# A change to a kernel

A Trainium2 kernel in raw Bass for eight cores. Each change is traced through the code before it is run; then its result is given, and at the end why.

## The inputs

From the reference program:

~~~python
kernel_name = 'mk_adaln_d1_jaxref_r8_4d2b70'
~~~

The reference program's inputs, by name, type and shape, before any split over the cores:

~~~text
L0_attn_x: float32 [8, 512, 128]
L0_attn_Wqkv: float32 [384, 128]
L0_attn_Wg: float32 [16, 128]
L0_attn_bg: float32 [16]
L0_attn_Wb: float32 [16, 128]
L0_attn_bb: float32 [16]
L0_attn_Wout: float32 [128, 128]
L0_ffn_norm1_w: float32 [128]
L0_ffn_norm2_w: float32 [128]
L0_ffn_wq: float32 [128, 128]
L0_ffn_wk: float32 [128, 128]
L0_ffn_wv: float32 [128, 128]
L0_ffn_wo: float32 [128, 128]
L0_ffn_router_w: float32 [128, 8]
L0_ffn_sh_gate: float32 [128, 256]
L0_ffn_sh_up: float32 [128, 256]
L0_ffn_sh_down: float32 [256, 128]
L0_ffn_e_gate: float32 [8, 128, 256]
L0_ffn_e_up: float32 [8, 128, 256]
L0_ffn_e_down: float32 [8, 256, 128]
L0_c: float32 [8, 128]
L0_wmod: float32 [128, 768]
~~~

## The kernel

This version passes the check below. Parts that the changes do not touch are left out, as marked.

~~~python
from contextlib import ExitStack
import concourse.bass as bass
from concourse import mybir
F32 = mybir.dt.float32
BF16 = mybir.dt.bfloat16
F32R = mybir.dt.float32r
ALU = mybir.AluOpType
ACT = mybir.ActivationFunctionType
AX = mybir.AxisListType.X
AXY = mybir.AxisListType.XY
P = 128
def adaln_block(nc, x, c, wmod, w_in, w_out, biases, w_attn, w_rout, norms, w_experts, out):
    T, D = x.shape
    H = (w_in.shape[1] - 3 * D) // 2
    DH = D // H
    NT = T // P
    E = w_rout.shape[1]
    FF = w_experts.shape[2] // 3
    NF = FF // P
    NE = E + 1
    LN_EPS, RMS_EPS, L2_EPS = 1e-5, 1e-6, 1e-12
    SCALE = float(DH) ** -0.5
    assert D == P and NT * P == T
    NSEG = P // H
    L = T // NSEG
    C = DH
    N = L // C
    R = 2 * DH
    HALF = N // 2
    WARM_START = 10
    WARM_H = 4
    WARM_SCORES = 1
    WARM_NORM = 4
    DIAGONALS_AT = 5
    KK_NEAR = 2
    WARM_KK = 2
    FACTORS_AFTER = (0, 0, 1, 1, 2, 1, 1, 2)
    assert sum(FACTORS_AFTER) == C
    NO = 4
    QPART = (0, 0, 0, 1, 1, 2)
    KPART = (0, 1, 2, 0, 1, 0)
    ROWS = DH * len(QPART)
    MROWS = 3
    NP = H // 2
    HT, TPH = T // 2, NT // 2
    NU = 2 * TPH
    PLACED = 3
    GP = 3
    GC = DH + 1
    NM = NE * NF
    LAG = 8
    NGU = 4
    FIRST_WEIGHED = (4, 7)
    WPARTS = 2
    rows_dram = nc.dram_tensor("score_rows", [2, NP - PLACED, 2, DH, len(QPART), T], BF16, kind="Internal").ap()
    comb_dram = nc.dram_tensor("combine_rows", [2, TPH * E, P], F32, kind="Internal").ap()
    top = ExitStack()
    with top:
        def sem(name):
            return top.enter_context(nc.semaphore(name))
        def sb(name, shape, dt=F32, stack=top):
            return stack.enter_context(nc.sbuf_tensor(name, shape, dt))
        psum = top.enter_context(nc.psum_tensor("psum", [P, 8, 512], F32))
        def bank(i):
            return psum[:, i, :]
        x_tok = sb("x_tok", [P, NT, D])
        rows = sb("rows", [P, 4, D])
        ident = sb("ident", [P, P])
# ... lines 69 to 76 left out
        w_in_sb = sb("w_in_sb", [P, 3 * D + 2 * H])
        w_out_sb = sb("w_out_sb", [P, D])
        w_attn_sb = sb("w_attn_sb", [P, 4, D])
        w_rout_sb = sb("w_rout_sb", [P, E])
        norm_w = sb("norm_w", [P, 2])
        place = sb("place", [P, 2, 3, PLACED, P], BF16)
        ones_rows = sb("ones_rows", [P, 1])
        v_ext = sb("v_ext", [P, NT, H, 32])
        rank = sb("rank", [P, TPH, E])
        mpad = sb("mpad", [P, 2, TPH, P], BF16)
        gather = sb("gather", [P, GP, 2, GC])
        oT = sb("oT", [P, T])
        gb_col = sb("gb_col", [P, 1])
        s_x = sem("x_loaded")
        s_w = sem("attention1_weights_loaded")
        s_c = sem("condition_loaded")
        s_wf = sem("ffn_weights_loaded")
        s_we = [sem(f"expert_weights_loaded{i}") for i in range(2)]
        s_const = sem("pool_constants")
        s_ident = sem("identity")
        s_silu = sem("condition_silu")
        s_wide = sem("condition_wide")
        s_mod = sem("modulation_products")
        s_rows = sem("modulation_rows")
        s_gates = sem("modulation_guarded")
        s_cols = sem("modulation_columns")
        s_stats = sem("ln_statistics")
        s_var = sem("ln_variances")
        s_rstd = sem("roots")
        s_xn = sem("x_normalised")
        s_xnT = sem("x_transposed")
        s_hT = sem("h_modulated")
        s_proj = sem("projected")
        s_qkv_act = sem("projection_out_act")
# ... lines 111 to 161 left out
        s_vch = sem("vector_chain")
# ... lines 163 to 165 left out
        with ExitStack() as gdn:
            def gb(name, shape, dt=F32):
                return sb(name, shape, dt, gdn)
# ... lines 169 to 177 left out
            PPS = sum(N * (C - j) * R for j in range(C))
# ... lines 179 to 205 left out
            TB = C * HALF * R * DH
# ... lines 207 to 211 left out
            SS, SD = (NSEG - 1) * DH * DH, (NSEG - 1) * D
# ... lines 213 to 219 left out
            PAIRS, NEAR = pairs_at[C - 1], pairs_at[KK_NEAR]
            kkp = tb1[:, TB - DH * PAIRS:TB].rearrange("p (d c) -> p d c", d=DH)
            kn_psum = bank(0).rearrange("p (d n i) -> p d n i", d=DH, i=C)
            def column(flat, j):
                return flat[:, pairs_at[j]:pairs_at[j + 1]].rearrange("p (n i) -> p n i", n=N)
# ... lines 225 to 236 left out
        def fb(name, shape, dt=F32):
            return sb(name, shape, dt, ffn)
# ... lines 239 to 254 left out
        NX = 4
# ... lines 256 to 258 left out
        after = ex[:, :, :, :].rearrange("p b k t -> p (b k t)")
        SL = max(NGU * HT, 2 * 2 * HT)
        sl = after[:, 0:NGU * HT].rearrange("p (b t) -> p b t", t=HT)
        cb = (cb_first, after[:, SL:SL + E * HT].rearrange("p (e t n) -> p e t n", e=E, n=P))
        NH = 32
# ... lines 264 to 329 left out
        s_wlo = sem("expert_weights_low")
        s_h2hi = sem("h2_high")
        s_h2lo = sem("h2_low")
        s_prod = sem("silu_times_up")
        s_wtd = [sem(f"expert_hidden_weighted{h}") for h in range(2)]
        s_wd = sem("down_weights_loaded")
        s_y0 = sem("residuals_added")
        s_dn = sem("expert_down")
        s_dT = sem("dT_out")
        s_fin = sem("block_out")
        s_st = sem("stored")
        s_normw = sem("norm_weights_scaled")
        NWA, NWF = 3, 3
        turns = [(h, p) for h in range(2) for p in range(NP)]
        NW = len(turns)
        groups = []
        for w, (h, p) in enumerate(turns):
            if p % GP == 0:
                groups.append([])
            groups[-1].append(w)
        group_of = [next(g for g, ws in enumerate(groups) if w in ws) for w in range(NW)]
        contexts_of = [1 + max(group_of[w] for w in range(NW) if turns[w][0] == h) for h in range(2)]
        TAIL = (("context_rows", 1, 4), ("output_projection", 3, 5), ("residual", 4, 5), ("rms", 5, 6),
                ("rms_root", 7, 6), ("rms_scale", 9, 7), ("h2_rows", 10, 10), ("h2_rest", 12, 12),
                ("logits", 12, 11), ("best_logit", 13, 11), ("find_first", 14, 11), ("second_logit", 15, 12),
# ... lines 355 to 357 left out
        LAST_SLOT = max(at for _, at, _ in TAIL)
        FIRST_TAIL = (NP + 2) * NU + 4
        def tail_at(h, slot):
            return [(kind, h, 0) for kind, *at in TAIL if at[h] == slot]
# ... lines 362 to 426 left out
        def released(u):
            reader, kind = readers[u[0]]
            until = order.index((kind, u[1], u[2])) + 1
            kinds = [k for r, k in readers.values() if r is reader]
            return reader, sum(s[0] in kinds for s in order[:until])
        def ring_bank(u):
            return bank(place_of[u] % 3)
        def tiles(h):
            return range(h * TPH, (h + 1) * TPH)
        def half_of(h):
            return slice(h * HT, (h + 1) * HT)
        def head(g):
            return slice(64 * g, 64 * (g + 1))
        block = top.enter_context(nc.Block())
        @block.sync
        def _(sp):
            sp.dma_start(x_tok[:, :, :], x.rearrange("(t p) d -> p t d", p=P)).then_inc(s_x, 16)
            sp.dma_start(w_in_sb[:, :], w_in).then_inc(s_w, 16)
            sp.dma_start(bias_sb[:, :], biases).then_inc(s_w, 16)
            sp.dma_start(w_out_sb[:, :], w_out).then_inc(s_w, 16)
            sp.dma_start(w_attn_sb[:, :, :], w_attn).then_inc(s_wf, 16)
            sp.dma_start(w_rout_sb[:, :], w_rout).then_inc(s_wf, 16)
            sp.dma_start(norm_w[:, :], norms).then_inc(s_wf, 16)
            sp.wait_ge(s_oT, 1)
            for e in range(2):
                sp.dma_start(w_raw[:, e, :], w_experts[:, e, 0:2 * FF]).then_inc(s_we[e], 16)
            def store(i, first, n, part, broadcast, ready, value):
                sp.wait_ge(ready, value)
                src = parts[PLACED * 2 * DH:P, i, part:part + 1, :] if broadcast else parts[PLACED * 2 * DH:P, i, part:part + n, :]
                if broadcast and n > 1:
                    src = src.broadcast_to([P - PLACED * 2 * DH, n, T])
                dst = rows_dram[i].rearrange("p g d r t -> (p g d) r t")
                sp.dma_start(dst[:, first:first + n, :], src).then_inc(s_stored[i], 16)
            store(0, 0, 3, 0, True, s_p1, 1)
            store(1, 5, 1, 0, True, s_p1, 2)
            store(0, 3, 2, 1, True, s_p2, 1)
            store(1, 3, 2, 0, False, s_p2, 2)
            store(0, 5, 1, 2, True, s_p3[0], 1)
            store(1, 0, 3, 0, False, s_p3[1], 1)
            sp.wait_ge(s_rows_set, 1)
            for i in range(2):
                sp.wait_ge(s_stored[i], 16 * 3)
                for g in range(2):
                    dst = (ks if i else qs)[64 * g:64 * g + ROWS, PLACED:NP, :]
                    sp.dma_start(dst, rows_dram[i, :, g].rearrange("p d r t -> (d r) p t")).then_inc(s_spread[i], 16)
            for e in range(2, NE):
                sp.wait_ge(s_wlo, WPARTS * (e - 1))
                sp.dma_start(w_raw[:, e % 2, :], w_experts[:, e, 0:2 * FF]).then_inc(s_we[e % 2], 16)
                if e == 2:
                    sp.dma_start(w_down[:, :, :], w_experts[:, :, 2 * FF:3 * FF]).then_inc(s_wd, 16)
            for h in range(2):
                sp.wait_ge(s_cmT, h + 1)
                sp.dma_start(comb_dram[h], combT[:, :]).then_inc(s_cst, 16)
                sp.wait_ge(s_cst, 16 * (h + 1))
                if h:
                    sp.wait_ge(s_pv, 2 * NW)
                spread = comb_dram[h].rearrange("(t e) n -> e t n", e=E)
                per = E // 4
                for e in range(E):
                    sp.dma_start(cb[h][:, e], spread[e].partition_broadcast(P)).then_inc(s_cld[h][e // per], 16)
            for tt in range(NT):
                sp.wait_ge(s_fin, tt + 1)
                sp.dma_start(out[tt * P:(tt + 1) * P, :], x_tok[:, tt, :]).then_inc(s_st, 16)
            sp.wait_ge(s_st, 16 * NT)
            sp.wait_ge(s_cst, 32)
        @block.gpsimd
        def _(pool):
            done = [0]
            def link(ins):
                done[0] += 1
                ins.then_inc(s_pch, 1)
                pool.wait_ge(s_pch, done[0])
            link(pool.memset(ident[:, :], 0.0))
            link(pool.affine_select(out=ident[:, :], in_=ident[:, :], compare_op=ALU.not_equal, fill=1.0, base=0,
                                    pattern=[[-1, P]], channel_multiplier=1))
            pool.sem_inc(s_ident, 1)
            pool.memset(eps_wide[:, 0, :], LN_EPS).then_inc(s_const, 1)
            pool.memset(eps_wide[:, 1, :], D * RMS_EPS).then_inc(s_const, 1)
# ... lines 505 to 508 left out
            def root(s_from, value, src, small, dst, s_to):
                n = dst.shape[1]
                pool.wait_ge(s_from, value)
                link(pool.tensor_tensor(above[:, 0:n], src, eps_wide[:, small, 0:n], ALU.add))
                pool.tensor_tensor(dst, above[:, 0:n], minus_half[:, 0:n], ALU.pow).then_inc(s_to, 1)
            root(s_var, NT, mv[:, :, 1], 0, rstd[:, :], s_rstd)
            link(pool.memset(head_mask[:, :], 1.0))
            link(pool.affine_select(out=head_mask[:, :], in_=head_mask[:, :], compare_op=ALU.is_ge, fill=0.0, base=0,
                                    pattern=[[-DH, H]], channel_multiplier=1))
            link(pool.affine_select(out=head_mask[:, :], in_=head_mask[:, :], compare_op=ALU.is_ge, fill=0.0, base=DH - 1,
                                    pattern=[[DH, H]], channel_multiplier=-1))
            link(pool.memset(gdiag[:, :, :, :], 0.0))
            link(pool.memset(sprod[:, 1:N, DH:R, :, DH:DH + 1], 0.0))
            link(pool.tensor_copy(rep[:, :, :, :], ident[:, :].rearrange("p (s h) -> p s h", s=NSEG).unsqueeze(3).broadcast_to([P, NSEG, H, DH])))
            pool.sem_inc(s_mask, 1)
            pool.wait_ge(s_gates, 1)
            pool.wait_ge(s_w, 16 * NWA)
            link(pool.tensor_tensor(w_out_sb[:, :], w_out_sb[:, :], rows[:, 0, :], ALU.mult))
            n3 = "p d (n i) -> p n i d"
            q4, k4 = (t[:, :, :].rearrange("p d (n i) -> p d n i", i=C) for t in (qn, kn))
            pool.wait_ge(s_decay, 1)
            pool.tensor_tensor(bdm[:, :, :, :], dm[:, :, :, :], gl[:, 1, :].rearrange("p (n i) -> p n i", i=C).unsqueeze(3).broadcast_to([P, N, C, C]), ALU.mult).then_inc(s_rhs, 1)
            diagonal = gdiag[:, :, :, :].rearrange("p n k r -> p n (k r)")[:, :, DH:DH * R:R + 1]
            pool.tensor_copy(diagonal, gm[:, :, C - 1:C].broadcast_to([P, N, DH])).then_inc(s_gdiag, 1)
            pool.wait_ge(s_kn, 1)
            pool.tensor_tensor(wz[:, :, :, DH:R], kn[:, :, :].rearrange(n3, i=C),
                               bgm[:, :, :].unsqueeze(3).broadcast_to([P, N, C, DH]), ALU.mult).then_inc(s_rhs, 1)
            pool.tensor_tensor(kd[:, :, :, :], kn[:, :, :].rearrange(n3, i=C),
                               dm[:, :, C - 1, :].unsqueeze(3).broadcast_to([P, N, C, DH]), ALU.mult).then_inc(s_kd, 1)
# ... lines 538 to 575 left out
            def split_maxima(w):
                pool.wait_ge(*released(("scores", w, NU - 1)))
                if w >= 2:
                    pool.wait_ge(s_ring, place_of[("maxima", w - 2, 0)] + 1)
                hi, mid, lo = (mpad[:, w % 2].rearrange("p t (g c) -> p t g c", g=2)[:, :, :, ROWS + i] for i in range(MROWS))
                m, a, b = negm[:, w % 2], mrest[:, w % 2, 0], mrest[:, w % 2, 1]
                link(pool.tensor_copy(hi, m))
                link(pool.tensor_tensor(a, m, hi, ALU.subtract))
                link(pool.tensor_copy(mid, a))
                pool.tensor_tensor(lo, a, mid, ALU.subtract).then_inc(s_mpart, 1)
            def maxima_beside(w):
                h, p = turns[w]
                pool.wait_ge(*released(("maxima", w, 0)))
                if p >= PLACED:
                    pool.wait_ge(s_spread[0], 32)
                pool.tensor_tensor(qs[:, p, half_of(h)], mrows[:, w % 2, :], qs[:, p, half_of(h)], ALU.add).then_inc(s_beside, 1)
            def weights_low(e, i):
                pool.wait_ge(s_whi, e + 1)
                piece = slice(i * 2 * FF // WPARTS, (i + 1) * 2 * FF // WPARTS)
                pool.tensor_tensor(w_lo[:, e, piece], w_raw[:, e % 2, piece], w_hi[:, e, piece], ALU.subtract).then_inc(s_wlo, 1)
            def weigh(u):
                h, e = u // NM, u % NM // NF - 1
                if u % NF == 0 and e % (E // 4) == 0:
                    pool.wait_ge(s_cld[h][e // (E // 4)], 16 * (E // 4))
                pool.wait_ge(s_prod, u + 1)
                pool.tensor_tensor(hid[:, u % NH, :], hid[:, u % NH, :], cb[h][:, e].rearrange("p t n -> p (t n)"), ALU.mult).then_inc(s_wtd[h], 1)
            for kind, a, b in order:
# ... lines 603 to 609 left out
                    mine = slice(a * TPH, (a + 1) * TPH)
                    root(s_rms2, (a + 1) * TPH, sums[:, mine], 1, rstd_f[:, mine], s_rms2s)
                elif kind == "block_residual":
                    mine = slice(a * TPH, (a + 1) * TPH)
                    pool.wait_ge(s_x3, (a + 1) * TPH)
                    link(pool.tensor_tensor(t512[:, mine, :], x3[:, mine, :], rows[:, 3, :].unsqueeze(1).broadcast_to([P, TPH, D]), ALU.mult))
                    pool.tensor_tensor(x_tok[:, mine, :], x_tok[:, mine, :], t512[:, mine, :], ALU.add).then_inc(s_y0, 1)
                elif kind == "weigh" and a < NM:
                    weigh(a)
        @block.scalar
        def _(act):
            act.dma_start(c_col[:, :], c).then_inc(s_c, 16)
            act.dma_start(wmod_sb[:, :], wmod).then_inc(s_c, 16)
            act.wait_ge(s_c, 32)
            act.activation(c_silu[:, :], c_col[:, :], ACT.Silu).then_inc(s_silu, 1)
            act.wait_ge(s_mod, 2)
            act.activation(rows[:, :, :].rearrange("p j d -> p (j d)"), bank(0), ACT.Copy).then_inc(s_rows, 1)
            act.wait_ge(s_w, 16 * NWA)
            act.wait_ge(s_cols, 1)
            act.wait_ge(s_xnT, 1)
            act.activation(hT[:, :], bank(2), ACT.Identity, scale=scale_shift[:, 1:2], bias=scale_shift[:, 0:1]).then_inc(s_hT, 1)
            act.activation(pause[:, :], scale_shift[:, 0:1], ACT.Sigmoid)
            act.wait_ge(s_gproj, 1)
            act.activation(gates[:, :, :, :].rearrange("p s g h -> p g s h"),
                           psum[0:L, NSEG - 1, 0:NSEG * 2 * H].rearrange("p (g s h) -> p g s h", g=NSEG, s=2), ACT.Copy).then_inc(s_graw, 1)
            act.wait_ge(s_glanes, 1)
            for i in range(2):
                act.activation(gl[:, i, :], bank(6)[:, i * L:(i + 1) * L], ACT.Sigmoid, bias=bias_sb[:, i:i + 1]).then_inc(s_gates_out, 1)
            for g in (0, 2):
                act.wait_ge(s_proj, g + 1)
                act.activation(qkv[:, :, 2 * g:2 * g + 2, :].rearrange("p s g d -> p g s d"),
                               psum[0:L, 2 * g:2 * g + 2, 0:3 * D].rearrange("p g (s d) -> p g s d", s=3), ACT.Copy).then_inc(s_qkv_act, 1)
            act.activation(pause[:, :], eps_wide[:, 0, 0:1], ACT.Sqrt)
# ... lines 643 to 674 left out
            def by_token_out(turn, g):
                act.wait_ge(s_t1, turn + 1)
                dst = tok16[:, g // 2, :, :, 4 * (g % 2):4 * (g % 2) + 4].rearrange("t s h r -> t r (s h)")
                act.activation(dst, psum[0:L, g, :].rearrange("t (r c) -> t r c", r=4), ACT.Copy).then_inc(s_tok, 1)
# ... lines 679 to 686 left out
            for i in range(2):
                act.wait_ge(s_stats2, 2 * i + 2)
                act.activation(x_tok[:, 2 * i:2 * i + 2, :].rearrange("p t d -> p (t d)"), bank(4 + i)[:, 0:2 * D], ACT.Copy).then_inc(s_x1, 1)
            act.wait_ge(s_wf, 16 * NWF)
            act.activation(norm_w[:, :], norm_w[:, :], ACT.Copy, scale=float(D) ** 0.5).then_inc(s_normw, 1)
            act.wait_ge(s_normw, 1)
            for tt in range(NT):
# ... lines 694 to 696 left out
            act.wait_ge(s_xrT, 2)
            act.activation(hTf[:, 0:T // 2], bank(6)[:, 0:T // 2], ACT.Copy, scale=norm_w[:, 0:1]).then_inc(s_hTf, 1)
            for i in range(2):
                act.wait_ge(s_qk, i + 1)
# ... lines 701 to 704 left out
            def placed_q(p):
                u = ("place_q", p, 0)
                act.wait_ge(s_ring, place_of[u] + 1)
                act.activation(qs[:, p, :], ring_bank(u), ACT.Copy).then_inc(s_rel_act, 1)
            def placed_k(p):
                u = ("place_k", p, 0)
                act.wait_ge(s_ring, place_of[u] + 1)
                own = head(0) if p == 0 else slice(0, P)
                act.activation(ks[own, p, :], ring_bank(u)[own], ACT.Identity, bias=ones_rows[own, 0:1]).then_inc(s_rel_act, 1)
            def maxima_out(w):
                u = ("maxima", w, 0)
                act.wait_ge(s_ring, place_of[u] + 1)
                if w >= 2:
                    act.wait_ge(s_beside, w - 1)
                act.activation(mrows[:, w % 2, :], ring_bank(u)[:, 0:HT], ACT.Copy).then_inc(s_rel_act, 1)
            def exponentials(n):
                act.wait_ge(s_x2, n + 1)
                if n >= NX:
                    act.wait_ge(s_pv, n - NX + 1)
                act.activation(ex[:, n % NX], psum[:, 3 + 2 * (n % 2):5 + 2 * (n % 2), :], ACT.Exp, scale=SCALE).then_inc(s_ex, 1)
            def weighted(g):
                if g == len(groups) - 1:
                    act.activation(pause[:, :], eps_wide[:, 0, 0:1], ACT.Silu)
                act.wait_ge(s_pv, 2 * groups[g][-1] + 2)
                if g >= 2:
                    act.wait_ge(s_ring, place_of[("context", g - 2, 0)] + 1)
                act.activation(ct[:, g % 2, :], bank(7)[:, 0:HT], ACT.Copy).then_inc(s_ct, 1)
            def weights_high(e):
                act.wait_ge(s_we[e % 2], 16 * (e // 2 + 1))
                act.activation(w_hi[:, e, :], w_raw[:, e % 2, :], ACT.Copy).then_inc(s_whi, 1)
            def context_rows_out(h):
                u = ("context_rows", h, 0)
                act.wait_ge(s_ring, place_of[u] + 1)
                act.activation(ctxT[:, half_of(h)], ring_bank(u)[:, 0:HT], ACT.Copy).then_inc(s_rel_act, 1)
            def squares(h):
                for tt in tiles(h):
                    act.wait_ge(s_x3, tt + 1)
                    act.activation(t512[:, tt, :], x3[:, tt, :], ACT.Square, accum_out=sums[:, tt:tt + 1]).then_inc(s_rms2, 1)
            def h2_rows_out(h):
                u = ("h2_rows", h, 0)
                act.wait_ge(s_ring, place_of[u] + 1)
                act.activation(h2T[:, half_of(h)], ring_bank(u)[:, 0:HT], ACT.Copy, scale=norm_w[:, 1:2]).then_inc(s_rel_act, 1)
                act.wait_ge(*released(u))
                act.activation(h2_hi[:, half_of(h)], h2T[:, half_of(h)], ACT.Copy).then_inc(s_h2hi, 1)
            def silu(u):
                act.wait_ge(s_gu, u + 1)
                act.activation(sl[:, u % NGU, :], bank(3 + u % NGU)[:, 0:HT], ACT.Silu).then_inc(s_sl, 1)
            for kind, a, b in order:
# ... lines 753 to 770 left out
                elif kind == "logits_tanh":
                    act.wait_ge(s_lgm, a + 1)
                    act.activation(th[:, 0], lg_less[:, :], ACT.Tanh, scale=0.5).then_inc(s_lge, 1)
                elif kind == "difference_tanh":
                    act.wait_ge(s_dd, a + 1)
                    act.activation(r1[:, 5, :], r1[:, 4, :], ACT.Tanh, scale=0.5).then_inc(s_de, 1)
                elif kind == "silu":
                    silu(a)
                elif kind == "down_out":
                    act.wait_ge(s_dn, (a + 1) * NM)
                    src = ring_bank(second_down) if a else bank(7)
                    act.activation(dT[:, half_of(a)], src[:, 0:HT], ACT.Copy, scale=gb_col[:, 0:1]).then_inc(s_dT, 1)
        @block.vector
        def _(dve):
            count = [0]
            def link(ins):
                count[0] += 1
                ins.then_inc(s_vch, 1)
                dve.wait_ge(s_vch, count[0])
# ... lines 790 to 792 left out
            link(dve.tensor_copy(ident_bf[:, :], ident[:, :]))
            link(dve.tensor_reduce(row_mask[:, :], ident[:, :].rearrange("p (h v) -> p v h", v=DH), AX, ALU.add))
            link(dve.tensor_reduce(ones_rows[:, :], ident[:, :].rearrange("p (g c) -> p g c", g=2)[:, :, ROWS:ROWS + MROWS], AXY, ALU.add))
            quarters = [ident[:, 2 * f * 32:2 * (f + 1) * 32].rearrange("p (g c) -> p g c", g=2)[:, :, 0:GP * GC].rearrange("p g (j c) -> p j g c", j=GP) for f in range(2)]
            link(dve.tensor_tensor(gather[:, :, :, :], quarters[0], quarters[1], ALU.add))
            dve.wait_ge(s_x, 16)
            for tt in range(NT):
                dve.bn_stats(st6[:, tt, :], x_tok[:, tt, :]).then_inc(s_stats, 1)
            dve.wait_ge(s_stats, NT)
            for tt in range(NT):
                dve.bn_aggr(mv[:, tt, :], st6[:, tt, :]).then_inc(s_var, 1)
            dve.wait_ge(s_silu, 1)
            dve.tensor_copy(c_wide[:, :], c_silu[:, 0:1].broadcast_to([P, P])).then_inc(s_wide, 1)
            dve.wait_ge(s_mod, 1)
            link(dve.tensor_copy(scale_shift[:, 0:1], bank(1)[:, 0:1]))
            link(dve.tensor_copy(gb_col[:, :], bank(1)[:, 2:3]))
            dve.tensor_scalar(scale_shift[:, 1:2], bank(1)[:, 1:2], 1.0, None, ALU.add).then_inc(s_cols, 1)
            dve.wait_ge(s_rstd, 1)
            dve.wait_ge(s_var, NT)
            for tt in range(NT):
                dve.tensor_scalar(xn[:, tt, :], x_tok[:, tt, :], mv[:, tt, 0:1], rstd[:, tt:tt + 1], ALU.subtract, ALU.mult).then_inc(s_xn, 1)
            dve.wait_ge(s_rows, 1)
            for g, sign in ((rows[:, 0, :], tmp[:, 0:D]), (rows[:, 3, :], tmp[:, 0:D]), (gb_col[:, :], gb_sign[:, :])):
                link(dve.tensor_scalar(sign, g, 0.0, 2.0, ALU.is_ge, ALU.mult))
                link(dve.scalar_tensor_tensor(g, g, -1.0, g, ALU.mult, ALU.max))
                link(dve.tensor_scalar(g, g, 0.25, None, ALU.max))
                link(dve.scalar_tensor_tensor(g, sign, -1.0, g, ALU.add, ALU.mult))
            link(dve.tensor_scalar(rows[:, 2, :], rows[:, 2, :], 1.0, None, ALU.add))
            dve.sem_inc(s_gates, 1)
            dve.wait_ge(s_gates_out, 2)
            a, bt = (gl[:, i, :].rearrange("p (n i) -> p n i", i=C) for i in range(2))
            flat = dm[:, :, :, :].rearrange("p n i j -> p n (i j)")
            for k in range(1, C):
                link(dve.tensor_tensor(flat[:, :, k * C:C * C:C + 1], flat[:, :, (k - 1) * C:(C - 1) * C:C + 1], a[:, :, k:C], ALU.mult))
            link(dve.tensor_tensor(gm[:, :, :], dm[:, :, :, 0], a[:, :, 0:1].broadcast_to([P, N, C]), ALU.mult))
            link(dve.scalar_tensor_tensor(bgm[:, :, :], gm[:, :, :], -1.0, bt, ALU.mult, ALU.mult))
            dve.sem_inc(s_decay, 1)
            for g in (1, 3):
                dve.wait_ge(s_proj, g + 1)
                dve.tensor_copy(qkv[:, :, 2 * g:2 * g + 2, :].rearrange("p s g d -> p g s d"),
                                psum[0:L, 2 * g:2 * g + 2, 0:3 * D].rearrange("p g (s d) -> p g s d", s=3)).then_inc(s_qkv_dve, 1)
            dve.wait_ge(s_sq, 1)
            link(dve.tensor_reduce(ss[:, 0, :], sq[:, 0].rearrange("p d t -> p t d"), AX, ALU.add))
            link(dve.tensor_scalar(ss[:, 0, :], ss[:, 0, :], L2_EPS * L2_EPS, None, ALU.max))
            dve.sem_inc(s_ss, 1)
            dve.wait_ge(s_lanes, 3)
            link(dve.tensor_tensor(wz[:, :, :, 0:DH], bank(3).rearrange("p (d n i) -> p n i d", d=DH, i=C),
                                   bt.unsqueeze(3).broadcast_to([P, N, C, DH]), ALU.mult))
            dve.sem_inc(s_vz, 1)
            dve.wait_ge(s_norm, 1)
            link(dve.reciprocal(ss[:, 0, :], ss[:, 0, :]))
            link(dve.tensor_tensor(kn[:, :, :], bank(0).rearrange("p (d t) -> p d t", d=DH), ss[:, 0, :].unsqueeze(1).broadcast_to([P, DH, L]), ALU.mult))
            dve.sem_inc(s_kn, 1)
            dve.wait_ge(s_qss, 1)
            link(dve.tensor_scalar(ss[:, 1, :], bank(2)[:, 0:L], L2_EPS * L2_EPS, None, ALU.max))
# ... lines 848 to 861 left out
            def scaled(j):
                summed = bank(5) if j < KK_NEAR else bank(2)
                link(dve.tensor_tensor(column(lm_psum, j), column(summed, j), bdm[:, :, j + 1:C, j], ALU.mult))
# ... lines 865 to 914 left out
            def row_of(j):
                return rows[:, j, :].unsqueeze(1).broadcast_to([P, NT, D])
# ... lines 917 to 928 left out
            for tt in range(NT):
                dve.scalar_tensor_tensor(xf[:, tt, :], t512[:, tt, :], rstd[:, tt:tt + 1], rows[:, 1, :], ALU.mult, ALU.add).then_inc(s_xf, 1)
            dve.wait_ge(s_xf, NT)
            dve.wait_ge(s_rmss, 1)
            for tt in range(NT):
                dve.tensor_scalar(xr[:, tt, :], xf[:, tt, :], rstd_f[:, tt:tt + 1], None, ALU.mult).then_inc(s_xr, 1)
            dve.wait_ge(s_xrT, NT)
            dve.wait_ge(s_normw, 1)
            dve.tensor_scalar(hTf[:, T // 2:T], bank(7)[:, 0:T // 2], norm_w[:, 0:1], None, ALU.mult).then_inc(s_hTf_dve, 1)
            for i in range(2):
                dve.wait_ge(s_p1, i + 1)
# ... lines 940 to 944 left out
            def values_out(j):
                for tt in range(NT):
                    pairs = v_ext[:, tt].rearrange("p (j g) c -> p j g c", g=2)[:, j:NP:GP, :, GC * j:GC * j + DH]
                    dve.tensor_copy(pairs, bank(5).rearrange("p (t j g d) -> p t j g d", t=NT, g=2, d=DH)[:, tt, j:NP:GP]).then_inc(s_v, 1)
# ... lines 949 to 953 left out
            dve.wait_ge(s_ring, place_of[u] + 1)
            dve.tensor_scalar(ks[head(1), 0, :], ring_bank(u)[head(1)], ones_rows[head(1), 0:1], None, ALU.add).then_inc(s_k0, 1)
            values_out(GP - 1)
            def row_maximum(w, i):
                u = ("scores", w, i)
                dve.wait_ge(s_ring, place_of[u] + 1)
                if i == 0 and w >= 2:
                    dve.wait_ge(s_mpart, w - 1)
                dve.tensor_reduce(negm[:, w % 2, i // 2, i % 2:i % 2 + 1], ring_bank(u), AX, ALU.max, negate=True).then_inc(s_rel_dve, 1)
            def context(g):
                u = ("context", g, 0)
                h, first = turns[groups[g][0]]
                n = 2 * len(groups[g])
                dve.wait_ge(s_ring, place_of[u] + 1)
                got = ring_bank(u)[:, 0:TPH * 2 * GP * GC].rearrange("p (t h c) -> p t h c", t=TPH, c=GC)[:, :, 0:n]
                link(dve.reciprocal(rc[:, :, 0:n], got[:, :, :, DH]))
                mine = ctx[:, h * TPH:(h + 1) * TPH, 2 * first * DH:(2 * first + n) * DH]
                link(dve.tensor_tensor(mine.rearrange("p t (h d) -> p t h d", d=DH),
                                       got[:, :, :, 0:DH], rc[:, :, 0:n].unsqueeze(3).broadcast_to([P, TPH, n, DH]), ALU.mult))
                dve.sem_inc(s_rel_dve, 1)
                dve.sem_inc(s_ctx, 1)
            def residual(h):
                u = ("output_projection", h, 0)
                dve.wait_ge(s_ring, place_of[u] + 1)
                for tt in tiles(h):
                    at = tt % TPH * D
                    dve.tensor_tensor(x3[:, tt, :], xf[:, tt, :], ring_bank(u)[:, at:at + D], ALU.add).then_inc(s_x3, 1)
                dve.wait_ge(s_x3, (h + 1) * TPH)
                dve.sem_inc(s_rel_dve, 1)
            def rms_scale(h):
                dve.wait_ge(s_rms2s, h + 1)
                for tt in tiles(h):
                    dve.tensor_scalar(xr[:, tt, :], x3[:, tt, :], rstd_f[:, tt:tt + 1], None, ALU.mult).then_inc(s_xr2, 1)
            def h2_rest(h):
                dve.wait_ge(s_h2hi, h + 1)
                dve.tensor_tensor(h2_lo[:, half_of(h)], h2T[:, half_of(h)], h2_hi[:, half_of(h)], ALU.subtract).then_inc(s_h2lo, 1)
            def wide(i):
                return r1[:, i, :].unsqueeze(2).broadcast_to([P, TPH, E])
            def first_of(pick):
                link(dve.tensor_reduce(r1[:, 1, :], pick, AX, ALU.max))
                link(dve.tensor_tensor(pick, pick, wide(1), ALU.is_equal))
            def best_logit(h):
                u = ("logits", h, 0)
                dve.wait_ge(s_ring, place_of[u] + 1)
                lg = ring_bank(u)[:, 0:TPH * E].rearrange("p (t e) -> p t e", t=TPH)
                link(dve.tensor_reduce(r1[:, 1, :], lg, AX, ALU.max))
                link(dve.tensor_tensor(less, lg, wide(1), ALU.subtract))
                dve.sem_inc(s_rel_dve, 1)
            def find_first():
                link(dve.scalar_tensor_tensor(rt[:, 2], less, 0.0, rank[:, :, :], ALU.is_ge, ALU.mult))
                first_of(rt[:, 2])
            def second_logit():
                link(dve.scalar_tensor_tensor(rt[:, 3], rt[:, 2], -3e38, less, ALU.mult, ALU.add))
                link(dve.tensor_reduce(second, rt[:, 3], AX, ALU.max))
                dve.sem_inc(s_lgm, 1)
            def find_second():
                link(dve.tensor_tensor(rt[:, 4], rt[:, 3], second.unsqueeze(2).broadcast_to([P, TPH, E]), ALU.is_equal))
                link(dve.tensor_tensor(rt[:, 4], rt[:, 4], rank[:, :, :], ALU.mult))
            def halves():
                link(dve.tensor_tensor(rt[:, 0], rt[:, 2], rt[:, 4], ALU.add))
                link(dve.tensor_tensor(rt[:, 1], rt[:, 4], rt[:, 2], ALU.subtract))
                link(dve.tensor_scalar(rt[:, 0], rt[:, 0], 0.5, None, ALU.mult))
            def exponents(h):
                dve.wait_ge(s_lge, h + 1)
                link(dve.tensor_scalar(th[:, 1], th[:, 0], -1.0, 1.0, ALU.mult, ALU.add))
                link(dve.reciprocal(th[:, 1], th[:, 1]))
                link(dve.scalar_tensor_tensor(th[:, 2], th[:, 0], 1.0, th[:, 1], ALU.add, ALU.mult))
            def difference():
                link(dve.tensor_reduce(r1[:, 2, :], th[:, 2, 0:TPH * E].rearrange("p (t e) -> p t e", e=E), AX, ALU.add))
                link(dve.reciprocal(r1[:, 2, :], r1[:, 2, :]))
                link(dve.scalar_tensor_tensor(r1[:, 4, :], th[:, 2, TPH * E:], 1.0, r1[:, 2, :], ALU.subtract, ALU.mult))
                dve.sem_inc(s_dd, 1)
            def combine(h):
                dve.wait_ge(s_de, h + 1)
                link(dve.scalar_tensor_tensor(rt[:, 1], rt[:, 1], 0.5, wide(5), ALU.mult, ALU.mult))
                link(dve.tensor_tensor(comb[:, :, :], rt[:, 0], rt[:, 1], ALU.add))
                dve.sem_inc(s_cm, 1)
            def combine_out(h):
                u = ("combine_rows", h, 0)
                dve.wait_ge(s_ring, place_of[u] + 1)
                if h:
                    dve.wait_ge(s_cst, 16)
                link(dve.tensor_copy(combT[:, :], ring_bank(u)[0:TPH * E, 0:P]))
                dve.sem_inc(s_rel_dve, 1)
                dve.sem_inc(s_cmT, 1)
            def product(u):
                dve.wait_ge(s_sl, u + 1)
                if u >= NH:
                    dve.wait_ge(s_dn, u - NH + 1)
                dve.tensor_tensor(hid[:, u % NH, :], bank(3 + u % NGU)[:, HT:2 * HT], sl[:, u % NGU, :], ALU.mult).then_inc(s_prod, 1)
            def weigh(u):
                h, e = u // NM, u % NM // NF - 1
                if u % NF == 0 and e % (E // 4) == 0:
                    dve.wait_ge(s_cld[h][e // (E // 4)], 16 * (E // 4))
                dve.wait_ge(s_prod, u + 1)
                dve.tensor_tensor(hid[:, u % NH, :], hid[:, u % NH, :], cb[h][:, e].rearrange("p t n -> p (t n)"), ALU.mult).then_inc(s_wtd[h], 1)
            def block_out(h):
                u = ("block_out", h, 0)
                dve.wait_ge(s_y0, h + 1)
                dve.wait_ge(s_ring, place_of[u] + 1)
                for tt in tiles(h):
                    at = tt % TPH * P
                    dve.tensor_tensor(x_tok[:, tt, :], x_tok[:, tt, :], ring_bank(u)[:, at:at + P], ALU.add).then_inc(s_fin, 1)
            for kind, a, b in order:
                if kind == "scores":
# ... lines 1059 to 1088 left out
                    product(a)
                elif kind == "weigh" and a >= NM:
                    weigh(a)
                elif kind == "block_out":
                    block_out(a)
        @block.tensor
        def _(pe):
            def keep_warm(n, dst, rhs):
                for _ in range(n):
                    pe.matmul(dst, ident[:, :], rhs, start=True, stop=True)
            pe.wait_ge(s_ident, 1)
            keep_warm(WARM_START, bank(3)[:, 0:P], ident[:, :])
            pe.wait_ge(s_c, 32)
            pe.wait_ge(s_silu, 1)
            for i, j in enumerate((0, 1, 5)):
                last = pe.matmul(bank(1)[:, i:i + 1], wmod_sb[:, j * D:(j + 1) * D], c_silu[:, 0:1], start=(i == 0), stop=True, skip_group_check=True)
            last.then_inc(s_mod, 1)
            pe.wait_ge(s_wide, 1)
            pe.matmul(bank(0), c_wide[:, :], wmod_sb[:, 2 * D:6 * D], start=True, stop=True).then_inc(s_mod, 1)
            for tt in range(NT):
                pe.wait_ge(s_xn, tt + 1)
                last = pe.transpose(bank(2)[:, tt * P:(tt + 1) * P], xn[:, tt, :], ident[:, :])
            last.then_inc(s_xnT, 1)
            keep_warm(WARM_H, bank(3)[:, 0:P], ident[:, :])
            pe.wait_ge(s_w, 16 * NWA)
            pe.wait_ge(s_rows, 1)
            pe.wait_ge(s_hT, 1)
            for s in range(NSEG):
                last = pe.matmul(psum[0:L, NSEG - 1, s * 2 * H:(s + 1) * 2 * H], hT[:, s * L:(s + 1) * L], w_in_sb[:, 3 * D:3 * D + 2 * H],
                                 start=(s == 0), stop=True, skip_group_check=True)
            last.then_inc(s_gproj, 1)
            for s in range(NSEG):
                if s == 2:
                    pe.wait_ge(s_graw, 1)
                    for i in range(2):
                        last = pe.transpose(bank(6)[:, i * L:(i + 1) * L], gates[:, i].rearrange("p s h -> p (s h)"), ident[0:L, 0:L])
                    last.then_inc(s_glanes, 1)
                if s == 6:
                    pe.wait_ge(s_gates_out, 2)
                last = pe.matmul(psum[0:L, s, 0:3 * D], hT[:, s * L:(s + 1) * L], w_in_sb[:, 0:3 * D], start=True, stop=True)
                if s % 2:
                    last.then_inc(s_proj, 1)
            pe.wait_ge(s_qkv_act, 2)
            pe.wait_ge(s_qkv_dve, 2)
            def lanes_of(b, comp):
                for d in range(DH):
                    src = qkv[:, comp].rearrange("p s (h d) -> p d (s h)", d=DH)[:, d, :]
                    last = pe.transpose(bank(b)[:, d * L:(d + 1) * L], src, ident[0:L, 0:L])
                last.then_inc(s_lanes, 1)
            lanes_of(0, 1)
# ... lines 1139 to 1143 left out
            last.then_inc(s_qss, 1)
            keep_warm(WARM_KK, bank(7), hT[:, :])
            for g, (dst, columns) in enumerate(((bank(5), slice(0, NEAR)), (bank(2), slice(NEAR, PAIRS)))):
                pe.wait_ge(s_kk, g + 1)
# ... lines 1148 to 1152 left out
            def decay_diagonals():
                pe.wait_ge(s_gdiag, 1)
                pe.wait_ge(s_kk, 2)
                pe.wait_ge(s_qraw, 1)
                for f in range(2):
                    pe.matmul(bank(f), ident[:, :], gdiag[:, f * HALF:(f + 1) * HALF].rearrange("p n k r -> p (n k r)"), start=True, stop=False, skip_group_check=True)
# ... lines 1159 to 1164 left out
            def transfer_term(i):
                for f in range(2):
                    pe.wait_ge(s_tb, 2 * i + f + 1)
                    last = pe.matmul(bank(f), ident[:, :], tb[:, f, i].rearrange("p n k r -> p (n k r)"), start=False, stop=(i == C - 1), skip_group_check=True)
                    if i == C - 1:
                        last.then_inc(s_tbs, 1)
            def output_factor(f, j):
                half = slice(f * HALF, (f + 1) * HALF)
                dst = bank(2 + f).rearrange("p (n i r) -> p n i r", n=HALF, r=R)
                pe.wait_ge(s_pp, j + 1)
                if j == 0:
                    pe.wait_ge(s_lm, 1)
                pe.matmul(dst[:, :, j:C, :], ident[:, :], pp[j][:, half], start=(j == 0), stop=False, skip_group_check=True)
                if j == C - 1:
                    pe.wait_ge(s_qg, 1)
                    pe.matmul(dst[:, :, :, DH:R], ident[:, :], qg[:, half], start=False, stop=True, skip_group_check=True).then_inc(s_pps, 1)
# ... lines 1181 to 1187 left out
            def own_outputs(f):
                own = py[:, f * HALF:(f + 1) * HALF].rearrange("p n i r -> p (n i) r")
                pe.wait_ge(s_py, f + 1)
                if f == 0:
                    pe.wait_ge(s_amc, 1)
                dst = bank(4 + f).rearrange("p (t r) -> p t r", r=R)
                pe.matmul(dst[:, :, 0:DH], ident[:, :], own[:, :, 0:DH], start=True, stop=False, skip_group_check=True)
                if f == 0:
                    pe.matmul(dst[:, 0:C, DH:R], ident[:, :], own[:, 0:C, DH:R], start=False, stop=False, skip_group_check=True)
            def outputs(n):
                f, at = n // HALF, n % HALF * C
                dst = bank(4 + f).rearrange("p (t r) -> p t r", r=R)[:, at:at + C, :]
                pe.wait_ge(s_op, n)
                for k in range(DH):
                    last = pe.matmul(dst, ident[:, :], oprod[:, n % NO, k], start=False, stop=(k == DH - 1), skip_group_check=True)
                last.then_inc(s_ops_step, 1)
# ... lines 1204 to 1243 left out
            def by_token(b, lhsT, rhs, n=D):
                for tt in range(NT):
                    last = pe.matmul(bank(b)[:, tt * n:(tt + 1) * n], lhsT[:, tt * P:(tt + 1) * P], rhs, start=(tt == 0), stop=True, skip_group_check=True)
                return last
            pe.wait_ge(s_oT, 1)
            for tt in range(NT):
                dst = bank(4 + tt // 2)[:, tt % 2 * D:(tt % 2 + 1) * D]
                pe.matmul(dst, oT[:, tt * P:(tt + 1) * P], w_out_sb[:, :], start=False, stop=True, skip_group_check=True).then_inc(s_ao, 1)
            pe.wait_ge(s_var2, NT)
            keep_warm(WARM_NORM, bank(2), oT[:, :])
            for tt in range(NT):
                pe.wait_ge(s_xr, tt + 1)
                pe.transpose(bank(6 + tt // 2)[:, tt % 2 * P:(tt % 2 + 1) * P], xr[:, tt, :], ident[:, :]).then_inc(s_xrT, 1)
            pe.wait_ge(s_wf, 16 * NWF)
            pe.wait_ge(s_hTf, 1)
            pe.wait_ge(s_hTf_dve, 1)
# ... lines 1260 to 1262 left out
            def take(u):
                i = place_of[u]
                if i >= 3:
                    pe.wait_ge(*released(ring[i - 3]))
                return ring_bank(u)
            def placement(kind, p):
                i = 0 if kind == "place_q" else 1
                dst = take((kind, p, 0))
                pe.wait_ge(s_p3[i], 1)
                pe.wait_ge(s_place, 1 + GP + 2 * len(QPART))
                for part in range(3):
                    last = pe.matmul(dst, place[:, i, part, p, :], parts[:, i, part, :], start=(part == 0), stop=(part == 2))
                last.then_inc(s_ring, 1)
# ... lines 1276 to 1290 left out
            def maxima(w):
                dst = take(("maxima", w, 0))
                pe.wait_ge(s_mpart, w + 1)
                for tt in range(TPH):
                    last = pe.matmul(dst[:, tt * P:(tt + 1) * P], mpad[:, w % 2, tt, :], ident_bf[:, :], start=(tt == 0), stop=True, skip_group_check=True)
                last.then_inc(s_ring, 1)
# ... lines 1297 to 1325 left out
            def contexts(g):
                dst = take(("context", g, 0))
                pe.wait_ge(s_ct, g + 1)
                n = 2 * GP * GC
                for tt in range(TPH):
                    last = pe.matmul(dst[:, tt * n:(tt + 1) * n], ct[:, g % 2, tt * P:(tt + 1) * P], gather[:, :, :, :].rearrange("p j g c -> p (j g c)"),
                                     start=(tt == 0), stop=True, skip_group_check=True)
                last.then_inc(s_ring, 1)
            def transposed(u, src, h):
                dst = take(u)
                for i, tt in enumerate(tiles(h)):
                    last = pe.transpose(dst[:, i * P:(i + 1) * P], src[:, tt, :], ident[:, :])
                last.then_inc(s_ring, 1)
            def projected(u, lhsT, rhs, h, n):
                dst = take(u)
                for i, tt in enumerate(tiles(h)):
                    last = pe.matmul(dst[:, i * n:(i + 1) * n], lhsT[:, tt * P:(tt + 1) * P], rhs, start=(i == 0), stop=True, skip_group_check=True)
                last.then_inc(s_ring, 1)
            def exactly(dst, w, rhs_hi, rhs_lo, start, stop):
                e, columns = w
                pe.matmul(dst, w_hi[:, e, columns], rhs_hi, start=start, stop=False, skip_group_check=True)
                pe.matmul(dst, w_lo[:, e, columns], rhs_hi, start=False, stop=False, skip_group_check=True)
                return pe.matmul(dst, w_hi[:, e, columns], rhs_lo, start=False, stop=stop, skip_group_check=True)
            def weights(u, which):
                at = which * FF + u % NF * P
                return u % NM // NF, slice(at, at + P)
# ... lines 1352 to 1416 left out
NCORES = 8
def build(nc, shapes):
    args = [nc.dram_tensor(name, shape, F32, kind="ExternalInput").ap() for name, shape in shapes]
    out = nc.dram_tensor("out", shapes[0][1], F32, kind="ExternalOutput").ap()
    adaln_block(nc, *args, out)
def kernel(L0_attn_x, L0_attn_Wqkv, L0_attn_Wg, L0_attn_bg, L0_attn_Wb, L0_attn_bb, L0_attn_Wout,
# ... lines 1423 to 1427 left out
    def arr(a):
        return np.ascontiguousarray(a)
    x = arr(L0_attn_x)
    D = x.shape[2]
    H = L0_attn_Wg.shape[0]
    w_in = arr(np.concatenate([arr(L0_attn_Wqkv), arr(L0_attn_Wg), arr(L0_attn_Wb)], axis=0).T)
    biases = arr(np.tile(np.stack([arr(L0_attn_bg), arr(L0_attn_bb)], axis=1), (P // H, 1)))
# ... lines 1435 to 1451 left out
~~~

## The check

Each version is built for the chip and then run in the instruction-level simulator with its race detector on. The run must end, and the outputs must be finite and agree with the reference within bounds. A version can fail by a data race, a semaphore race, a deadlock, NaN or inf, wrong values, a read of memory that it has not written, or a refusal by the build. The simulator fills memory that was never written with NaN and refuses most reads of bytes that still belong to an earlier tile.

## Change 1, to the kernel above

~~~diff
--- before.py
+++ after.py
@@ -27,8 +27,8 @@
     N = L // C
     R = 2 * DH
     HALF = N // 2
-    WARM_START = 10
-    WARM_H = 4
+    WARM_START = 14
+    WARM_H = 1
     WARM_SCORES = 1
     WARM_NORM = 4
     DIAGONALS_AT = 5
@@ -90,6 +90,8 @@
         s_x = sem("x_loaded")
         s_w = sem("attention1_weights_loaded")
         s_c = sem("condition_loaded")
+        s_wm = sem("modulation_weights_loaded")
+        s_wo = sem("output_weights_loaded")
         s_wf = sem("ffn_weights_loaded")
         s_we = [sem(f"expert_weights_loaded{i}") for i in range(2)]
         s_const = sem("pool_constants")
@@ -339,7 +341,7 @@
         s_fin = sem("block_out")
         s_st = sem("stored")
         s_normw = sem("norm_weights_scaled")
-        NWA, NWF = 3, 3
+        NWA, NWF = 2, 3
         turns = [(h, p) for h in range(2) for p in range(NP)]
         NW = len(turns)
         groups = []
@@ -443,7 +445,8 @@
             sp.dma_start(x_tok[:, :, :], x.rearrange("(t p) d -> p t d", p=P)).then_inc(s_x, 16)
             sp.dma_start(w_in_sb[:, :], w_in).then_inc(s_w, 16)
             sp.dma_start(bias_sb[:, :], biases).then_inc(s_w, 16)
-            sp.dma_start(w_out_sb[:, :], w_out).then_inc(s_w, 16)
+            sp.wait_ge(s_wm, 16)
+            sp.dma_start(w_out_sb[:, :], w_out).then_inc(s_wo, 16)
             sp.dma_start(w_attn_sb[:, :, :], w_attn).then_inc(s_wf, 16)
             sp.dma_start(w_rout_sb[:, :], w_rout).then_inc(s_wf, 16)
             sp.dma_start(norm_w[:, :], norms).then_inc(s_wf, 16)
@@ -522,7 +525,7 @@
             link(pool.tensor_copy(rep[:, :, :, :], ident[:, :].rearrange("p (s h) -> p s h", s=NSEG).unsqueeze(3).broadcast_to([P, NSEG, H, DH])))
             pool.sem_inc(s_mask, 1)
             pool.wait_ge(s_gates, 1)
-            pool.wait_ge(s_w, 16 * NWA)
+            pool.wait_ge(s_wo, 16)
             link(pool.tensor_tensor(w_out_sb[:, :], w_out_sb[:, :], rows[:, 0, :], ALU.mult))
             n3 = "p d (n i) -> p n i d"
             q4, k4 = (t[:, :, :].rearrange("p d (n i) -> p d n i", i=C) for t in (qn, kn))
@@ -619,15 +622,15 @@
         @block.scalar
         def _(act):
             act.dma_start(c_col[:, :], c).then_inc(s_c, 16)
-            act.dma_start(wmod_sb[:, :], wmod).then_inc(s_c, 16)
-            act.wait_ge(s_c, 32)
+            act.dma_start(wmod_sb[:, :], wmod).then_inc(s_wm, 16)
+            act.wait_ge(s_c, 16)
             act.activation(c_silu[:, :], c_col[:, :], ACT.Silu).then_inc(s_silu, 1)
+            act.wait_ge(s_w, 16 * NWA)
+            act.wait_ge(s_xnT, 1)
+            act.wait_ge(s_cols, 1)
+            act.activation(hT[:, :], bank(2), ACT.Identity, scale=scale_shift[:, 1:2], bias=scale_shift[:, 0:1]).then_inc(s_hT, 1)
             act.wait_ge(s_mod, 2)
             act.activation(rows[:, :, :].rearrange("p j d -> p (j d)"), bank(0), ACT.Copy).then_inc(s_rows, 1)
-            act.wait_ge(s_w, 16 * NWA)
-            act.wait_ge(s_cols, 1)
-            act.wait_ge(s_xnT, 1)
-            act.activation(hT[:, :], bank(2), ACT.Identity, scale=scale_shift[:, 1:2], bias=scale_shift[:, 0:1]).then_inc(s_hT, 1)
             act.activation(pause[:, :], scale_shift[:, 0:1], ACT.Sigmoid)
             act.wait_ge(s_gproj, 1)
             act.activation(gates[:, :, :, :].rearrange("p s g h -> p g s h"),
@@ -803,14 +806,16 @@
                 dve.bn_aggr(mv[:, tt, :], st6[:, tt, :]).then_inc(s_var, 1)
             dve.wait_ge(s_silu, 1)
             dve.tensor_copy(c_wide[:, :], c_silu[:, 0:1].broadcast_to([P, P])).then_inc(s_wide, 1)
-            dve.wait_ge(s_mod, 1)
-            link(dve.tensor_copy(scale_shift[:, 0:1], bank(1)[:, 0:1]))
-            link(dve.tensor_copy(gb_col[:, :], bank(1)[:, 2:3]))
-            dve.tensor_scalar(scale_shift[:, 1:2], bank(1)[:, 1:2], 1.0, None, ALU.add).then_inc(s_cols, 1)
             dve.wait_ge(s_rstd, 1)
             dve.wait_ge(s_var, NT)
             for tt in range(NT):
                 dve.tensor_scalar(xn[:, tt, :], x_tok[:, tt, :], mv[:, tt, 0:1], rstd[:, tt:tt + 1], ALU.subtract, ALU.mult).then_inc(s_xn, 1)
+            dve.wait_ge(s_mod, 1)
+            link(dve.tensor_copy(scale_shift[:, 0:1], bank(1)[:, 0:1]))
+            link(dve.tensor_scalar(scale_shift[:, 1:2], bank(1)[:, 1:2], 1.0, None, ALU.add))
+            dve.sem_inc(s_cols, 1)
+            link(dve.tensor_copy(gb_col[:, :], bank(1)[:, 2:3]))
+            dve.sem_inc(s_cols, 1)
             dve.wait_ge(s_rows, 1)
             for g, sign in ((rows[:, 0, :], tmp[:, 0:D]), (rows[:, 3, :], tmp[:, 0:D]), (gb_col[:, :], gb_sign[:, :])):
                 link(dve.tensor_scalar(sign, g, 0.0, 2.0, ALU.is_ge, ALU.mult))
@@ -1098,20 +1103,19 @@
                     pe.matmul(dst, ident[:, :], rhs, start=True, stop=True)
             pe.wait_ge(s_ident, 1)
             keep_warm(WARM_START, bank(3)[:, 0:P], ident[:, :])
-            pe.wait_ge(s_c, 32)
+            for tt in range(NT):
+                pe.wait_ge(s_xn, tt + 1)
+                last = pe.transpose(bank(2)[:, tt * P:(tt + 1) * P], xn[:, tt, :], ident[:, :])
+            last.then_inc(s_xnT, 1)
+            pe.wait_ge(s_wm, 16)
             pe.wait_ge(s_silu, 1)
             for i, j in enumerate((0, 1, 5)):
                 last = pe.matmul(bank(1)[:, i:i + 1], wmod_sb[:, j * D:(j + 1) * D], c_silu[:, 0:1], start=(i == 0), stop=True, skip_group_check=True)
             last.then_inc(s_mod, 1)
             pe.wait_ge(s_wide, 1)
             pe.matmul(bank(0), c_wide[:, :], wmod_sb[:, 2 * D:6 * D], start=True, stop=True).then_inc(s_mod, 1)
-            for tt in range(NT):
-                pe.wait_ge(s_xn, tt + 1)
-                last = pe.transpose(bank(2)[:, tt * P:(tt + 1) * P], xn[:, tt, :], ident[:, :])
-            last.then_inc(s_xnT, 1)
             keep_warm(WARM_H, bank(3)[:, 0:P], ident[:, :])
             pe.wait_ge(s_w, 16 * NWA)
-            pe.wait_ge(s_rows, 1)
             pe.wait_ge(s_hT, 1)
             for s in range(NSEG):
                 last = pe.matmul(psum[0:L, NSEG - 1, s * 2 * H:(s + 1) * 2 * H], hT[:, s * L:(s + 1) * L], w_in_sb[:, 3 * D:3 * D + 2 * H],
@@ -1123,6 +1127,10 @@
                     for i in range(2):
                         last = pe.transpose(bank(6)[:, i * L:(i + 1) * L], gates[:, i].rearrange("p s h -> p (s h)"), ident[0:L, 0:L])
                     last.then_inc(s_glanes, 1)
+                if s == 0:
+                    pe.wait_ge(s_rows, 1)
+                if s == 1:
+                    pe.wait_ge(s_cols, 2)
                 if s == 6:
                     pe.wait_ge(s_gates_out, 2)
                 last = pe.matmul(psum[0:L, s, 0:3 * D], hT[:, s * L:(s + 1) * L], w_in_sb[:, 0:3 * D], start=True, stop=True)
~~~

### Trace

1. Hunks in order.
- Constants: `WARM_START` 10→14 and `WARM_H` 4→1; these are PE writes into bank 3.
- New semaphores `s_wm` and `s_wo`.
- `NWA` 3→2, so waits on `s_w` become 32.
- SP: a wait on `s_wm` comes before the w_out load, and that load now counts on `s_wo`.
- Pool: the `s_w` wait before the w_out multiply becomes `s_wo` 16.
- ACT: wmod counts on `s_wm`, `s_c` waits for 16, and `hT` (reads bank 2) moves ahead of `rows` (reads bank 0).
- DVE: `xn` moves ahead of the bank 1 reads; `s_cols` rises twice.
- PE: transposes into bank 2 move ahead of the modulation products (banks 1 and 0); the `s_c` wait becomes `s_wm`; the `s_rows` wait moves into the loop at s == 0, and an `s_cols` wait for 2 is added at s == 1.

2. Semaphore counts. `s_w` now has two producers, w_in and biases, 16 each, total 32. The printed waits are ACT and PE at `16 * NWA` = 32, which only both complete loads can meet. `s_wm`, `s_wo` and `s_c` each have one printed DMA and wait for 16. The Trainium skill's DMA page says that only the full 16 means all data landed, and that two in-flight DMAs sharing a semaphore can fool an intermediate wait. No printed wait on these is intermediate, so the sums are exact.

3. Does any reader of `w_out_sb` rely on the old `s_w`? The first reader is Pool's in-place multiply, right after `pool.wait_ge(s_wo, 16)`. It is linked, so Pool waits for it to complete before `s_gdiag` rises. PE's `decay_diagonals` waits for `s_gdiag`, and PE's w_out matmuls are issued later, after `s_oT`. Pool's printed code reads neither w_in nor biases, so its lost wait on them costs nothing.

4. Who reads `wmod_sb` and `c_col`? `c_silu` reads `c_col` after `s_c` 16, the only load on that semaphore. PE reads `wmod_sb` after `pe.wait_ge(s_wm, 16)`, and `c_silu` after `s_silu`. `c_wide` is covered by `s_wide`. ACT no longer waits for wmod itself, but its only products from wmod arrive through `s_mod` and `s_cols`.

5. Can the new order lock?
- DVE: `s_silu` (ACT, from the c load), `c_wide`, `s_rstd`, four `xn` tiles, then `s_mod` 1.
- Pool's `root` needs `s_var` = NT, which DVE raised before the `s_silu` wait, so `s_rstd` comes.
- PE: warm matmuls, transposes at `s_xn` 1 to NT, `s_xnT`, then `s_wm`, `s_silu`, three column products, `s_mod` = 1, `s_wide`, bank 0 product, `s_mod` = 2.
- ACT after `s_silu`: `s_w` 32, `s_xnT` 1, `s_cols` 1 (DVE after `s_mod` 1), `hT`, `s_mod` 2, `rows`.
- PE then waits for `s_hT`, which needs nothing PE issues later.
- SP's `s_wm` wait depends on a DMA that ACT issues second with no wait in front. The x, w_in and bias loads are ahead of SP's wait. No cycle.

6. Loop on PE. `kn_psum` fills a bank with DH × N × C columns; at DH = 8 and L = 64 that is 512, which agrees with NSEG = 8. The gate projection writes bank 7, columns 0 to 255, with start only at s = 0, after `s_hT`. At s = 0 PE waits for `s_rows`, which ACT raises after `s_mod` 2 and before its `s_gproj` wait; PE has already issued `s_gproj` anyway. At s = 1 it waits for `s_cols` 2, which DVE raises before DVE's own `s_rows` wait. At s = 2 it waits for `s_graw` as before. A middle trip such as s = 4 adds no wait, and s = 7 writes bank 7 after `s_graw` was met at s = 2.

7. Is bank 0 overwritten while ACT reads it? PE's first later write to bank 0 is s = 0 of the qkv loop, behind `s_rows`, raised on completion of the `rows` activation. The gate matmuls that now overlap `rows` go to bank 7, a different bank.

8. Is bank 1 overwritten while DVE reads it? The DVE sequence is a linked copy of column 0, a linked tensor_scalar of column 1, `s_cols` = 1, a linked copy of column 2 into `gb_col`, `s_cols` = 2. `s_hT` alone would cover only the first two reads; the third can overlap ACT's `hT`. PE's write to bank 1 at s = 1 is behind the value 2, so the third read is finished. DVE reading bank 1 beside PE's bank 0 product or ACT's bank 2 read involves distinct banks, outside the PSUM collision rule.

9. Bank 2 and bank 3. Transposes write bank 2, and only the last signals. TensorE matmuls complete in program order by the Trainium skill's TensorE page, so `s_xnT` covers all four. ACT reads after it; PE overwrites at s = 2, long after `s_hT`. Bank 3 holds only PE's warm writes, each start=True, until s = 3, so the changed counts alter no result.

10. `scale_shift` reaches ACT fully written? Both columns are linked before the first `s_cols` increment, so completion precedes it. A wait for 1 can be met only by that first increment, since DVE raises the second later in order. `gb_col` is then changed in place by DVE after its linked copy, so that read is ordered too.

11. `xn` moved earlier: it reads `x_tok`, `mv` and `rstd`. `s_x` 16, `s_var` NT and `s_rstd` 1 all stand before it. The separate `s_var` wait covers `mv`. `rows` is changed by DVE only after `s_rows`, and Pool reads it after `s_gates`.

12. Does `hT` share bytes with `wmod_sb`, which the bank 0 product may still read while `hT` is written? Their declarations are left out. Separate tensors on open stacks would not overlap, and nothing printed suggests an alias. No operand takes a new shape or memory, so legality does not change. Two more semaphores fit unless the kernel already stands at the semaphore limit; the full count cannot be formed.

13. Weighing: no fault followed. The riskiest new access is PE's overwrite of bank 1 at s = 1 against the late `gb_col` read, closed by `pe.wait_ge(s_cols, 2)`. Next is bank 0 against `rows`, closed by `pe.wait_ge(s_rows, 1)` at s = 0. The residue is unseen aliasing or an unseen wait on `s_c` or `s_w`. The forecast is that the version will pass.

Verdict before the run: it passes the check (chance of passing: 91 in 100).

### Result

The version passed the check. It also gave the right result on a Trainium2 chip.

## Why change 1 passed

A near version failed with a data race:

~~~text
PsumBankConflict: PSUM bank conflict (core 0): PE WRITE(psum) and the earlier DVE READ(psum) both use PSUM bank 1, partitions 0-31, and nothing orders them: the earlier instruction is DVE instruction #22 and engine PE is only synchronized with DVE instructions through #21.
Prior Instruction I-963 : DVE TensorCopy out=[dt.float32@gb_col_set:[[1, 128], [1, 1]]] in=[dt.float32@psum_set+514:[[4096, 128], [1, 1]]]  update:S[vector_chain]++1
[cut]
~~~

From that version to this one:

~~~diff
--- before.py
+++ after.py
@@ -816,4 +816,5 @@
             dve.sem_inc(s_cols, 1)
             link(dve.tensor_copy(gb_col[:, :], bank(1)[:, 2:3]))
+            dve.sem_inc(s_cols, 1)
             dve.wait_ge(s_rows, 1)
             for g, sign in ((rows[:, 0, :], tmp[:, 0:D]), (rows[:, 3, :], tmp[:, 0:D]), (gb_col[:, :], gb_sign[:, :])):
@@ -1129,4 +1130,6 @@
                 if s == 0:
                     pe.wait_ge(s_rows, 1)
+                if s == 1:
+                    pe.wait_ge(s_cols, 2)
                 if s == 6:
                     pe.wait_ge(s_gates_out, 2)
~~~

The easiest place to break was PSUM bank 1. This change moves the `gb_col` copy out of what `s_cols` 1 covers: DVE raises `s_cols` after the two `scale_shift` columns, and only then runs `link(dve.tensor_copy(gb_col[:, :], bank(1)[:, 2:3]))`. ACT's `hT` needs just the first count, so PE's `s_hT` wait does not cover that copy, and neither does the `s_rows` wait at s == 0. At s == 1 PE writes `psum[0:L, s, 0:3 * D]`, which is bank 1.

The second `dve.sem_inc(s_cols, 1)`, after the linked copy, and `pe.wait_ge(s_cols, 2)` order that write behind the read. In the earlier kernel the copy came before the one `s_cols` increment, so `s_hT` carried it.

The near version lacks exactly these two additions. Its message names a PE write and the DVE TensorCopy from `psum_set+514` into `gb_col_set`. 514 is column 2 of bank 1. PE was synchronized with DVE only through #21, and the copy is #22. The part of the message shown here does not print the PE instruction, but the s = 1 projection is PE's first write to bank 1 after the column products, and the wait that removes the fault stands right before it.

The rule comes from the message and the PSUM page: two engines on one bank and quadrant must be ordered.

The trace in hindsight. The forecast was right, and step 8 decided it: `s_hT` covers only the first two reads, and value 2 covers the third. The near version's message confirms that.

Step 4 is false in "its only products from wmod arrive through `s_mod` and `s_cols`". ACT also reads `gb_col` as a scale in `down_out`, after `s_dn`; its DVE guard ends before `s_gates`. The verdict is untouched.

The counts hold: `s_w` 32, `s_cols` 2, gate columns 0 to 255, bank 512.

Step 12 rested on left-out declarations and an uncounted semaphore total. The pass settles both doubts for this build and these inputs; the chip gave the right result too.

To carry over. When a semaphore increment is moved ahead of a later read of the same PSUM bank, check that the next writer of that bank on another engine waits for a count raised after the last read, not only for a chain through the first count.
